# A change to a kernel

A Trainium2 kernel in raw Bass. Each change is traced through the code before it is run; then its result is given, and at the end why.

## The inputs

From the reference program:

~~~python
kernel_name = 'mk_xattn_ffn_d1_seqx_r4_0ca18f'
~~~

The reference program's inputs, by name, type and shape:

~~~text
x: float32 [16, 128, 1024]
ctx_4096: float32 [16, 128, 1024]
L0_xattn_Wq: float32 [512, 128]
L0_xattn_Wk: float32 [512, 128]
L0_xattn_Wv: float32 [512, 128]
L0_xattn_Wo: float32 [128, 512]
L0_xattn_bo: float32 [128]
L0_xattn_g: float32 [1, 128, 1]
L0_ffn_Wq: float32 [64, 1024]
L0_ffn_Wr: float32 [48, 64]
L0_ffn_aux_keys: float32 [256, 64]
L0_ffn_aux_values: float32 [256, 1024]
L0_ffn_Wvd: float32 [64, 1024]
L0_ffn_Wvu: float32 [1024, 64]
L0_ffn_Wu1: float32 [256, 1024]
L0_ffn_bu1: float32 [256]
L0_ffn_Wu2: float32 [1, 256]
L0_ffn_bu2: float32 [1]
L0_ffn_gate_w1: float32 []
L0_ffn_gate_bias: float32 []
L0_ffn_log_rel: float32 [256]
~~~

## The kernel

This version passes the check below. Parts that the changes do not touch are left out, as marked.

~~~python
import concourse.bass as bass
from concourse import mybir
from contextlib import ExitStack
F32 = mybir.dt.float32
F32R = mybir.dt.float32r
ALU = mybir.AluOpType
ACT = mybir.ActivationFunctionType
AX = mybir.AxisListType.X
P = 128
B = 16
C = 128
N = 1024
H, DH = 8, 64
HD = H * DH
T = HD // P
J = N // P
HALF = N // 2
PAIR = 2 * H
EARLY = 8
YB = 4
BY_VECTOR = 4
BLK = 32
QUAD = P // BLK
MOVED = 16 * QUAD * QUAD
LN_EPS = 1e-5
NORM_FLOOR = 1e-24
BOT, RDIM, NSLOT, TOPK, VB = 64, 48, 256, 8, 64
UH = N // 4
UQ = UH + BOT
NEG = -3.0e38
TAU_LOW, TAU_HIGH, EARLY_EXIT = 0.5, 2.0, 0.05
def wait(engine, sem, value):
    if value > 0:
        engine.wait_ge(sem, value)
def place(h):
    return (h % 2) * (H // 2) + h // 2
def attention_ffn_kernel(nc, x, ctx_rows, ctx_cols, WqT_raw, WkT_raw, Wv_rows, WoT_rows, bo_row, g_col, Wuq_cols,
# ... lines 38 to 40 left out
    with ctx:
        def sb(name, shape, dt=F32, scope=ctx):
            return scope.enter_context(nc.sbuf_tensor(name, shape, dt))
        def sem(name):
            return ctx.enter_context(nc.semaphore(name))
        X = sb("x_all", [P, B, N])
# ... lines 47 to 52 left out
        VV = sb("VV", [P, NSLOT // P, P])
# ... lines 54 to 85 left out
        kt = sb("kt", [P, T, N], scope=att)
# ... lines 87 to 89 left out
        ekT = sb("ekT", [P, T, QUAD, J * BLK], scope=att)
        ctxT = sb("ctxT", [P, 2, J, C], scope=att)
        g_sb = sb("g_sb", [P, HD], scope=att)
        U = sb("U", [P, H, C], scope=att)
# ... lines 94 to 99 left out
        valuesT = stage2[:, 0:2 * N].rearrange("p (j s) -> p j s", j=J)
        WvdT = stage2[:, 2 * N:2 * N + HD].rearrange("p (j d) -> p j d", j=J)
# ... lines 102 to 145 left out
        def ps(name, shape):
            return ctx.enter_context(nc.psum_tensor(name, shape, F32))
# ... lines 148 to 151 left out
        ob = ps("ob", [P, HALF])
        slot = [k_slot, q_slot]
        def k_psum(b, i):
            return q_slot if b == 0 and i % 2 else k_slot
        def unit_psum(b):
            return gm if b < EARLY else turn[:, b % 2 * HALF:(b % 2 + 1) * HALF]
        def early_step(b, i):
            return 4 * (b - B - 1) + i
# ... lines 160 to 162 left out
        def score_psum(b):
            return k_slot[:, b * HALF:(b + 1) * HALF] if b < 2 else small[b % 2]
        def query_psum(b):
            return q_slot[:, b % 2 * HALF:b % 2 * HALF + P] if b >= B - 2 else small[b % 2][:, 0:P]
        def queries(b):
            if b == B:
                return range(B - 2, B)
            return range(2 * (b - EARLY - 1), 2 * (b - EARLY))
        def last_parts(b):
            return [slice(0, HALF), slice(HALF, N)] if b == B - 1 else [slice(0, N)]
# ... lines 173 to 192 left out
        u_done = sem("u_done")
        vv_prod = sem("vv_prod")
        vv_copied = sem("vv_copied")
        rk_prod = sem("rk_prod")
        rk_copied = sem("rk_copied")
        b1_prod = sem("b1_prod")
# ... lines 199 to 206 left out
        x_hi = sem("x_hi")
        x_split = sem("x_split")
        ctx_hi_done = sem("ctx_hi_done")
        ctx_lo_done = sem("ctx_lo_done")
        k_prod = sem("k_prod")
        k_max = sem("k_max")
        k_exp = sem("k_exp")
        k_T = sem("k_T")
        k_moved = [sem(f"k_moved{k}") for k in range(2)]
        krec_done = sem("krec_done")
        kscale_done = sem("kscale_done")
        g_prod = sem("g_prod")
        g_copied = sem("g_copied")
        m_prod = sem("m_prod")
        mt_copied = sem("mt_copied")
        mt_biased = sem("mt_biased")
        q_prod = sem("q_prod")
        q_max = sem("q_max")
        q_sub = sem("q_sub")
# ... lines 226 to 286 left out
        wrec_done = sem("wrec_done")
        oscale_done = sem("oscale_done")
        y_ready = sem("y_ready")
        y_last = sem("y_last")
        block = ctx.enter_context(nc.Block())
        PERIODS = B + 3
        TABLES, FFN_DMAS = 5, 5
        def has(b):
            return 0 <= b < B
        @block.sync
        def _(sp):
            def load_ctx(b):
                wait(sp, ctx_hi_done, b)
                wait(sp, ctx_lo_done, b)
                sp.dma_start(ctx_in[:, :], ctx_rows[b]).then_inc(ctx_loaded, 16)
            def load_ctxT(b):
                wait(sp, g_prod, 2 * (b - 1))
                sp.dma_start(ctxT[:, b % 2, :, :], ctx_cols[b]).then_inc(ctxT_in[b % 2], 16)
            def load_x(b):
                sp.dma_start(X[:, b, :], x[b]).then_inc(x_in[b % 2], 16)
            def move_k(b, half):
                sp.wait_ge(k_T, 4 * b + 2 * half + 2)
                wait(sp, g_prod, 2 * (b - 1) + half + 1)
                for q in range(QUAD):
                    for a in range(QUAD):
                        sp.dma_start(ekT[q * BLK:(q + 1) * BLK, 2 * half:2 * half + 2, a, :],
                                     kt[a * BLK:(a + 1) * BLK, 2 * half:2 * half + 2,
                                        q * J * BLK:(q + 1) * J * BLK]).then_inc(k_moved[half], 16)
            sp.dma_start(WkT_in, WkT_raw).then_inc(k_weights_in, 16)
            load_ctx(0)
            load_x(0)
            sp.dma_start(WqT_in, WqT_raw).then_inc(q_weights_in, 16)
            sp.dma_start(Wv_in, Wv_rows).then_inc(head_weights_in, 16)
            sp.dma_start(WoT_in, WoT_rows).then_inc(head_weights_in, 16)
            load_ctxT(0)
            load_ctx(1)
            load_x(1)
            sp.dma_start(ident[:, :], identity).then_inc(ident_in, 16)
            sp.dma_start(bo_bc[:, :], bo_row.broadcast_to([P, C])).then_inc(side_in, 16)
            sp.dma_start(g_in[:, :], g_col).then_inc(side_in, 16)
            load_ctxT(1)
            for b in range(B):
                if 2 <= b + 1 < B:
                    load_x(b + 1)
                move_k(b, 0)
                if b >= 2:
                    load_ctxT(b)
                if 2 <= b + 2 < B:
                    load_ctx(b + 2)
                move_k(b, 1)
            for half in range(2):
                sp.wait_ge(k_moved[half], MOVED * B)
            sp.dma_start(Wuq_in[:, :, :], Wuq_cols).then_inc(wuq_in, 16)
            sp.dma_start(bu1[:, :], bu1_row.broadcast_to([P, UH])).then_inc(ffn_in, 16)
            sp.wait_ge(q_prod, 4 * B)
            sp.wait_ge(g_prod, 2 * B)
            sp.wait_ge(m_prod, B)
            for src, dst in ((Wu2_row.broadcast_to([P, UH]), Wu2[:, :]),
                             (bu2_row.broadcast_to([P, 1]), bu2[:, :]),
                             (gate_w_row.broadcast_to([P, 1]), gate_w[:, :]),
                             (gate_b_row.broadcast_to([P, 1]), gate_b[:, :])):
                sp.dma_start(dst, src).then_inc(ffn_in, 16)
            sp.dma_start(WvuT_in[:, :], WvuT_raw).then_inc(wvu_in, 16)
            for b in range(B - BY_VECTOR):
                sp.wait_ge(y_ready, b + 1)
                sp.dma_start(out[b], y_out[:, b % YB, :]).then_inc(out_stored[b % YB], 16)
            parts = 0
            for b in range(B - BY_VECTOR, B):
                for cols in last_parts(b):
                    parts += 1
                    sp.wait_ge(y_last, parts)
                    sp.dma_start(out[b][:, cols], y_out[:, b % YB, cols]).then_inc(out_stored[b % YB], 16)
            for k in range(YB):
                sp.wait_ge(out_stored[k], 16 * (B // YB + (k == YB - 1)))
        @block.tensor
        def _(pe):
            def product(dst, lhs, rhs):
                nc.tensor.matmul(dst, lhs[0], rhs[0], start=True, stop=False)
                nc.tensor.matmul(dst, lhs[1], rhs[0], start=False, stop=False)
                return nc.tensor.matmul(dst, lhs[0], rhs[1], start=False, stop=True)
            def k_tile(b, i):
                pe.wait_ge(ctx_lo_done, b + 1)
                wait(pe, k_exp, 4 * b + i - (b == 0))
                for n in range(2):
                    cols = slice(n * HALF, (n + 1) * HALF)
                    last = product(k_psum(b, i)[:, cols], [w[:, i * P:(i + 1) * P] for w in WkT],
                                   [ctx_hi[:, b % 2, cols], ctx_lo[:, b % 2, cols]])
                last.then_inc(k_prod, 1)
            def q_pair(b, i):
                pe.wait_ge(x_split, b + 1)
                wait(pe, q_sub, 4 * b + i)
                for n in range(2):
                    rows = slice((2 * i + n) * P, (2 * i + n + 1) * P)
                    last = product(q_slot[:, n * HALF:(n + 1) * HALF],
                                   [xn_hi[:, b % 2, rows], xn_lo[:, b % 2, rows]], [w[:, :] for w in WqT])
                last.then_inc(q_prod, 1)
            def q_turn(b, i):
                pe.wait_ge(q_mul, 4 * b + i + 1)
                for t in range(T):
                    for n in range(2):
                        last = nc.tensor.transpose(turn[:, (2 * t + n) * P:(2 * t + n + 1) * P],
                                                   qs_sb[:, i % 2, n * HALF + t * P:n * HALF + (t + 1) * P],
                                                   ident[:, :])
                last.then_inc(q_T, 1)
            def g_part(b, half, js):
                if js[0] == 0:
                    pe.wait_ge(k_moved[half], MOVED * (b + 1))
                    if half == 0:
                        pe.wait_ge(ctxT_in[b % 2], 16 * (b // 2 + 1))
                        wait(pe, mt_copied, b)
                cols = slice(half * 2 * P, (half + 1) * 2 * P)
                for j in js:
                    last = nc.tensor.matmul(gm[:, cols], ctxT[:, b % 2, j, :], ekT[:, 2 * half:2 * half + 2, :, j * BLK:(j + 1) * BLK],
                                            start=(j == 0), stop=(j == J - 1))
                if js[-1] == J - 1:
                    last.then_inc(g_prod, 1)
            def m_product(b):
                pe.wait_ge(g_copied, b + 1)
                for h in range(H):
                    r = DH * (h % 2)
                    last = nc.tensor.matmul(gm[r:r + DH, (h // 2) * C:(h // 2 + 1) * C],
                                            g_sb[:, h * DH:(h + 1) * DH], U[:, place(h), :], start=True, stop=True)
                last.then_inc(m_prod, 1)
            def o_pair(b, i):
# ... lines 411 to 417 left out
                for j in (2 * i, 2 * i + 1):
                    for t in range(T):
                        last = nc.tensor.matmul(ob[:, (j % 4) * C:(j % 4 + 1) * C],
                                                q_hd[:, t, j * P:(j + 1) * P], mt_sb[:, b % 2, t, :],
                                                start=(t == 0), stop=(t == T - 1))
                last.then_inc(o_prod, 1)
            def o_turn(b):
                pe.wait_ge(o_scaled, b + 1)
                for j in range(J):
                    last = nc.tensor.transpose(turn[:, j * P:(j + 1) * P], o_sb[:, b % 2, j, :], ident[:, :])
                last.then_inc(o_T, 1)
            def head_products():
                pe.wait_ge(head_weights_in, 16 * 2)
                for h in range(H):
                    r = DH * (h % 2)
                    last = nc.tensor.matmul(turn[:, place(h) * C:(place(h) + 1) * C], Wv_in[r:r + DH, h // 2, :],
                                            WoT_in[r:r + DH, h // 2, :], start=True, stop=True)
                last.then_inc(u_prod, 1)
            def value_products():
                pe.wait_ge(table_in, 16 * TABLES)
                for s in range(NSLOT // P):
                    for j in range(J):
                        last = nc.tensor.matmul(ob[:, s * VB:(s + 1) * VB], valuesT[:, j, s * P:(s + 1) * P],
                                                WvdT[:, j, :], start=(j == 0), stop=(j == J - 1))
                last.then_inc(vv_prod, 1)
                nc.tensor.matmul(ob[0:RDIM, NSLOT:2 * NSLOT], WrT, keysT, start=True, stop=True).then_inc(rk_prod, 1)
            def score_product():
                pe.wait_ge(vv_copied, 1)
                pe.wait_ge(rk_copied, 1)
                nc.tensor.matmul(ob[0:BOT, 0:NSLOT], Wr_in, rkT, start=True, stop=True).then_inc(b1_prod, 1)
            def h_transpose(b, k):
                pe.wait_ge(h_done, b + 1)
                wait(pe, hT_hi_done, b - 1)
                wait(pe, hT_lo_done, b - 1)
                for j in range(J):
                    last = nc.tensor.transpose(slot[k][:, j * P:(j + 1) * P], hbuf[:, k, j * P:(j + 1) * P],
                                               ident[:, :])
                last.then_inc(h_T, 1)
            def hidden_products(b, k):
                pe.wait_ge(hT_hi_done, b + 1)
                pe.wait_ge(hT_lo_done, b + 1)
                before = b if b < EARLY else b - 1
                wait(pe, units_biased, before)
                wait(pe, rows_copied, before)
                dst = unit_psum(b)
                for j in range(J):
                    for n, (a, c) in enumerate(((0, 0), (1, 0), (0, 1))):
                        last = nc.tensor.matmul(dst[:, 0:UQ], hT[a][:, k, j, :], WuqT[c][:, j, :],
                                                start=(j == 0 and n == 0), stop=(j == J - 1 and n == 2))
                last.then_inc(units_prod, 1)
            def query_transpose(b, k):
                pe.wait_ge(rows_copied, max(b, EARLY - 1) + 1)
                wait(pe, query_done, b - 1)
                nc.tensor.transpose(query_psum(b), q_rows[:, b, :], ident[:, :]).then_inc(rows_T, 1)
            def score(b):
                pe.wait_ge(query_done, b + 1)
                if b >= 4:
                    pe.wait_ge(masked, b - 1)
                nc.tensor.matmul(score_psum(b), query[:, b, :], scoreB[:, :], start=True, stop=True).then_inc(scores, 1)
            def hidden_step(b):
                if b == EARLY + 5:
                    pe.wait_ge(logsum_done, 1)
                    pe.wait_ge(query_done, 2 * (b - EARLY - 1))
                    nc.tensor.matmul(logtotal_psum, ones[:, :], logsum[:, :], start=True, stop=True).then_inc(logtotal, 1)
                if b + 1 < B:
                    if b == 0:
# ... lines 484 to 514 left out
            def take_turn(user, b, i=0):
                if used:
                    before, n = used.pop()
                    pe.wait_ge(copies[before][0], n)
                used.append((user, copies[user][1] * b + i + 1))
            pe.wait_ge(k_weights, 2)
            for b in range(PERIODS):
                p, o, e = b - 1, b - 2, b - 3
                for i in range(4):
                    if has(b):
                        k_tile(b, i)
                    qb, qi = (p, i - 2) if i >= 2 else (o, i + 2)
                    if has(qb):
                        if qb == 0 and qi == 0:
                            pe.wait_ge(u_done, 1)
                            pe.wait_ge(ident_in, 16)
                        take_turn(q_turn, qb, qi)
                        q_turn(qb, qi)
                    if has(p):
                        if p == 0 and i == 0:
                            pe.wait_ge(q_weights, 2)
                            pe.wait_ge(k_exp, 4)
                        q_pair(p, i)
                        if p == 0 and i == 1:
                            g_part(p, 0, range(0, 8))
                        if p == 0 and i == 3:
                            g_part(p, 1, range(0, 8))
                        if p > 0 and i == 0:
                            g_part(p, 0, range(0, 4))
                        if p > 0 and i == 1:
                            g_part(p, 0, range(4, 8))
                        if p > 0 and i == 2:
                            g_part(p, 1, range(0, 8))
                        if i == 3:
                            m_product(p)
                    if has(e) and i == 2:
                        take_turn(o_turn, e)
                        o_turn(e)
                    if has(o):
                        o_pair(o, i)
                    if b == 0 and i == 3:
                        head_products()
                    if b == 1 and i == 2:
                        value_products()
                    if b == 1 and i == 3:
                        score_product()
                    if b == B and i == 3:
                        pe.wait_ge(k_exp, 4 * B)
                        h_transpose(0, 0)
                    if early_step(b, i) >= 0:
                        hidden_step(early_step(b, i))
            for b in range(EARLY, B + 1):
                hidden_step(b)
            def w_transpose(b, k):
                pe.wait_ge(w_done, b + 1)
                wait(pe, wT_copied, b)
                for s in range(NSLOT // P):
                    last = nc.tensor.transpose(w_psum[:, s * C:(s + 1) * C], w_sb[:, k, s * P:(s + 1) * P],
                                               ident[:, :])
                last.then_inc(w_T, 1)
            def z_product(b, k):
                pe.wait_ge(wT_copied, b + 1)
                wait(pe, z_split, b)
                for s in range(NSLOT // P):
                    last = nc.tensor.matmul(z_psum, VV[:, s, :], wT[:, k, s, :], start=(s == 0),
                                            stop=(s == NSLOT // P - 1))
                last.then_inc(z_prod, 1)
            def f_product(b, k):
# ... lines 583 to 609 left out
        def _(act):
            def ctx_high(b):
                act.wait_ge(ctx_loaded, 16 * (b + 1))
                wait(act, k_prod, 4 * (b - 1))
                nc.scalar.copy(ctx_hi[:, b % 2, :], ctx_in[:, :]).then_inc(ctx_hi_done, 1)
            def x_layernorm(b):
                act.wait_ge(x_rstd, b + 1)
                act.wait_ge(x_nb, b + 1)
                wait(act, x_split, b)
                nc.scalar.activation(xn[:, :], X[:, b, :], ACT.Identity, bias=nb[:, :],
                                     scale=rstd[:, :]).then_inc(x_norm, 1)
            def x_high(b):
                act.wait_ge(x_norm, b + 1)
                wait(act, q_prod, 4 * (b - 1))
                nc.scalar.copy(xn_hi[:, b % 2, :], xn[:, :]).then_inc(x_hi, 1)
            def k_exponential(b, i):
                act.wait_ge(k_max, 4 * b + i + 1)
                wait(act, k_T, 4 * b + i - 1)
                wait(act, krec_done, b - 1)
                nc.scalar.activation(ek[:, i % 2, :], k_psum(b, i)[:, :], ACT.Exp, bias=nkm[:, i:i + 1],
                                     accum_out=ksum[:, b % 2, i:i + 1]).then_inc(k_exp, 1)
            def g_copy(b):
                act.wait_ge(g_prod, 2 * (b + 1))
                wait(act, m_prod, b)
                nc.scalar.copy(g_sb[:, :], gm[:, :]).then_inc(g_copied, 1)
            def q_exponential(b, i):
                act.wait_ge(q_sub, 4 * b + i + 1)
                nc.scalar.activation(qs_sb[:, i % 2, :], qs_sb[:, i % 2, :], ACT.Exp).then_inc(q_exp, 1)
            def q_copy(b, i):
                act.wait_ge(q_T, 4 * b + i + 1)
                wait(act, o_prod, 4 * (b - 1) + i + 1)
                nc.scalar.copy(q_hd[:, :, 2 * i * P:2 * (i + 1) * P],
                               turn[:, :].rearrange("p (t n) -> p t n", t=T)).then_inc(q_copied, 1)
            def o_copy(b, half):
                act.wait_ge(o_prod, 4 * b + 2 * (half + 1))
                wait(act, o_T, b - 1)
                wait(act, l2_sum, 2 * b)
                nc.scalar.copy(o_sb[:, b % 2, 4 * half:4 * half + 4, :],
                               ob[:, :].rearrange("p (j c) -> p j c", c=C)).then_inc(o_copied, 1)
            def o_square(b, half):
                act.wait_ge(o_copied, 2 * b + half + 1)
                wait(act, rn_pow, b)
                wait(act, o_T, b)
# ... lines 653 to 656 left out
            def mt_scale(b):
                act.wait_ge(m_prod, b + 1)
                act.wait_ge(kscale_done, b + 1)
                wait(act, o_prod, 4 * (b - 1))
                for t in range(T):
                    last = nc.scalar.mul(mt_sb[:, b % 2, t, :], gm[:, t * C:(t + 1) * C], kscale[:, t:t + 1])
                last.then_inc(mt_copied, 1)
            def h_scale(b, k):
                act.wait_ge(nb2_done, b + 1)
                wait(act, h_T, b - 1)
                wait(act, y_done, b - 1)
                nc.scalar.activation(hbuf[:, k, :], X[:, b, :], ACT.Identity, bias=nb2[:, b, :],
                                     scale=rstd2[:, b, :]).then_inc(h_done, 1)
            def hT_high(b, k):
                act.wait_ge(h_T, b + 1)
                wait(act, units_prod, b - 1)
                nc.scalar.copy(hT[0][:, k, :, :], slot[k][:, :].rearrange("p (j c) -> p j c", j=J)).then_inc(hT_hi_done, 1)
            def unit_gelu(b, k):
                act.wait_ge(units_biased, b + 1)
                nc.scalar.activation(units[:, k, :], units[:, k, :], ACT.Gelu_apprx_tanh).then_inc(gelu_done, 1)
            def unit_sum(b, k):
                act.wait_ge(gelu_weighted, b + 1)
                nc.scalar.activation(units[:, k, :], units[:, k, :], ACT.Identity,
                                     accum_out=learned[:, b, :]).then_inc(learned_done, 1)
# ... lines 681 to 694 left out
                if 0 < b < B:
                    unit_sum(b - 1, (b - 1) % 2)
            for weights, raw, come, done in ((WkT, WkT_in, k_weights_in, k_weights),
                                             (WqT, WqT_in, q_weights_in, q_weights)):
                act.wait_ge(come, 16)
                nc.scalar.copy(weights[0][:, :], raw).then_inc(done, 1)
                if weights is WkT:
                    ctx_high(0)
            x_layernorm(0)
            x_high(0)
            for b in range(PERIODS):
                p, o, e = b - 1, b - 2, b - 3
                for i in range(4):
                    if i == 0 and has(o):
                        mt_scale(o)
                    if i == 0 and has(e):
                        o_copy(e, 1)
                    if i == 2 and has(o):
                        o_copy(o, 0)
                    qb, qi = (p, i - 1) if i else (o, 3)
                    if has(qb):
                        q_exponential(qb, qi)
                    if has(b):
                        k_exponential(b, i)
                    if i == 1 and has(b + 1):
                        ctx_high(b + 1)
                    qb, qi = (p, i - 2) if i >= 2 else (o, i + 2)
                    if has(qb):
                        if qb == 0 and qi == 0:
                            act.wait_ge(k_weights, 2)
                            act.wait_ge(q_weights, 2)
                        q_copy(qb, qi)
                    if i == 0 and has(e):
                        o_square(e, 1)
                    if i == 3 and has(o):
                        o_square(o, 0)
                    if i == 1 and 0 < b < B:
                        x_layernorm(b)
                    if i == 2:
                        if has(p) and p > 0:
                            g_copy(p)
                        if 0 < b < B:
                            x_high(b)
                    if b == 1 and i == 0:
                        act.wait_ge(u_prod, 1)
                        nc.scalar.copy(U[:, :, :].rearrange("p h c -> p (h c)"), turn[:, :]).then_inc(u_done, 1)
                    if b == 1 and i == 3:
                        g_copy(0)
                        act.wait_ge(vv_prod, 1)
                        nc.scalar.copy(VV[:, :, :].rearrange("p s (r d) -> p s r d", d=VB),
                                       ob[:, 0:2 * VB].rearrange("p (s d) -> p s d", d=VB).unsqueeze(2).broadcast_to(
                                           [P, NSLOT // P, P // VB, VB])).then_inc(vv_copied, 1)
                        act.wait_ge(rk_prod, 1)
                        nc.scalar.copy(rkT, ob[0:RDIM, NSLOT:2 * NSLOT]).then_inc(rk_copied, 1)
                        act.wait_ge(score_zeros, 1)
                        nc.scalar.mul(scoreB[0:BOT, NSLOT:2 * NSLOT], keysT,
                                      float(BOT) ** -0.5).then_inc(score_ready, 1)
                    if b == 2 and i == 0:
                        act.wait_ge(b1_prod, 1)
                        nc.scalar.mul(scoreB[0:BOT, 0:NSLOT], ob[0:BOT, 0:NSLOT],
                                      float(RDIM) ** -0.5).then_inc(score_ready, 1)
                    if b == B and i == 2:
                        act.wait_ge(wuq_in, 16)
                        nc.scalar.copy(WuqT[0][:, :, :], Wuq_in[:, :, :]).then_inc(wuq_hi, 1)
                    if b == B and i == 3:
                        for half in range(2):
                            act.wait_ge(k_moved[half], MOVED * B)
                        h_scale(0, 0)
                        h_scale(1, 1)
                    if early_step(b, i) >= 0:
                        hidden_step(early_step(b, i))
            for b in range(EARLY, B + 1):
                hidden_step(b)
            def softmax_exp(b, k):
                act.wait_ge(logits_ready, b + 1)
                wait(act, w_T, b - 1)
                nc.scalar.activation(w_sb[:, k, :], logits[:, k, :], ACT.Exp, bias=nlmax[:, k:k + 1],
                                     accum_out=wsum[:, b, :]).then_inc(w_done, 1)
            def wT_copy(b, k):
                act.wait_ge(w_T, b + 1)
                wait(act, z_prod, b - 1)
                nc.scalar.copy(wT[:, k, :, :].rearrange("p s c -> p (s c)"), w_psum).then_inc(wT_copied, 1)
            def zT_copy(b, k):
                act.wait_ge(z_prod, b + 1)
                wait(act, f_prod, b - 1)
                nc.scalar.copy(zT[:, k, :], z_psum).then_inc(z_copied, 1)
            def f_scale(b, k):
                act.wait_ge(oscale_done, b // 2 + 1)
                act.wait_ge(f_prod, b + 1)
                wait(act, out_stored[b % YB], 16 * (b // YB))
                nc.scalar.mul(y_out[:, b % YB, :], slot[k][:, :], oscale[:, b, :]).then_inc(f_scaled, 1)
# ... lines 786 to 805 left out
        def _(pool):
            def ctx_low(b):
                pool.wait_ge(ctx_hi_done, b + 1)
                nc.gpsimd.tensor_tensor(ctx_lo[:, b % 2, :], ctx_in[:, :], ctx_hi[:, b % 2, :].bitcast(F32),
                                        ALU.subtract).then_inc(ctx_lo_done, 1)
            def rstd_pow(b):
                pool.wait_ge(x_mv, b + 1)
                wait(pool, x_norm, b)
                wait(pool, x_nb, b)
                nc.gpsimd.tensor_scalar(ve[:, :], mv1[:, 1:2], LN_EPS, None, ALU.add).then_inc(x_ve, 1)
                pool.wait_ge(x_ve, b + 1)
                nc.gpsimd.tensor_tensor(rstd[:, :], ve[:, :], half_neg[:, 0:1], ALU.pow).then_inc(x_rstd, 1)
            def x_low(b):
                pool.wait_ge(x_hi, b + 1)
                nc.gpsimd.tensor_tensor(xn_lo[:, b % 2, :], xn[:, :], xn_hi[:, b % 2, :].bitcast(F32),
                                        ALU.subtract).then_inc(x_split, 1)
            def q_scale(b, i):
                pool.wait_ge(q_rec, 4 * b + i + 1)
                e = qs_sb[:, i % 2, :].rearrange("p (m d) -> p m d", d=DH)
                nc.gpsimd.tensor_tensor(e, e, qrec[:, i % 2, :].unsqueeze(2).broadcast_to([P, PAIR, DH]),
                                        ALU.mult).then_inc(q_mul, 1)
            def mt_bias(b):
                pool.wait_ge(mt_copied, b + 1)
                pool.wait_ge(bo_halved, 1)
                nc.gpsimd.tensor_tensor(mt_sb[:, b % 2, 0, :], mt_sb[:, b % 2, 0, :], bo_bc[:, :],
                                        ALU.add).then_inc(mt_biased, 1)
            def norm_scale(b):
                pool.wait_ge(l2_sum, 2 * (b + 1))
                nc.gpsimd.tensor_scalar(l2c[:, :], l2[:, :], NORM_FLOOR, None, ALU.max).then_inc(l2_clamped, 1)
                pool.wait_ge(l2_clamped, b + 1)
                nc.gpsimd.tensor_tensor(rn[:, :], l2c[:, :], half_neg[:, 0:J], ALU.pow).then_inc(rn_pow, 1)
                pool.wait_ge(rn_pow, b + 1)
                nc.gpsimd.tensor_tensor(o_sb[:, b % 2, :, :], o_sb[:, b % 2, :, :],
                                        rn[:, :].unsqueeze(2).broadcast_to([P, J, C]), ALU.mult).then_inc(o_scaled, 1)
            def rstd2_pow(b):
                pool.wait_ge(mv2_done, b + 1)
                nc.gpsimd.tensor_scalar(ve2[:, :], mv2[:, b, 1:2], LN_EPS, None, ALU.add).then_inc(ve2_done, 1)
                pool.wait_ge(ve2_done, b + 1)
                nc.gpsimd.tensor_tensor(rstd2[:, b, :], ve2[:, :], half_neg[:, 0:1], ALU.pow).then_inc(rstd2_done, 1)
            def hidden_sum(b):
                pool.wait_ge(h_done, b + 1)
                nc.gpsimd.tensor_tensor(X[:, b, :], X[:, b, :], hbuf[:, b % 2, :], ALU.add).then_inc(y_done, 1)
            nc.gpsimd.memset(half_neg[:, :], -0.5).then_inc(consts, 1)
            nc.gpsimd.memset(ones[:, :], 1.0).then_inc(consts, 1)
            pool.wait_ge(consts, 2)
            nc.gpsimd.memset(scoreB[BOT:P, :], 0.0).then_inc(score_zeros, 1)
            pool.wait_ge(score_zeros, 1)
            rstd_pow(0)
            x_low(0)
            ctx_low(1)
            nc.gpsimd.dma_start(valuesT, values_cols).then_inc(table_in, 16)
            nc.gpsimd.dma_start(WvdT, Wvd_cols).then_inc(table_in, 16)
            nc.gpsimd.dma_start(keysT, keysT_raw).then_inc(table_in, 16)
            nc.gpsimd.dma_start(WrT, WrT_raw).then_inc(table_in, 16)
            nc.gpsimd.dma_start(Wr_in, Wr_raw).then_inc(table_in, 16)
            for n in range(2):
                nc.gpsimd.dma_start(scoreB[BOT:BOT + 1, n * NSLOT:(n + 1) * NSLOT], log_rel_row).then_inc(log_rel_in, 16)
            for b in range(PERIODS):
                p, o, e = b - 1, b - 2, b - 3
                for i in range(4):
                    if i == 0 and has(o):
                        mt_bias(o)
                    qb, qi = (p, i - 1) if i else (o, 3)
                    if has(qb):
                        q_scale(qb, qi)
# ... lines 871 to 873 left out
                        rstd2_pow(e - 1)
                    if i == 1 and b > 0 and has(b + 1):
                        ctx_low(b + 1)
                    if i == 1 and has(e):
                        norm_scale(e)
                    if i == 3 and 0 < b < B:
                        x_low(b)
                    if b == B and i == 3:
                        for half in range(2):
                            pool.wait_ge(k_moved[half], MOVED * B)
                        nc.gpsimd.memset(q_rows[:, :, BOT:P], 1.0).then_inc(query_ones, 1)
                    if early_step(b, i) >= 0:
                        hidden_sum(early_step(b, i))
            rstd2_pow(B - 1)
            def output_scale(b):
                pool.wait_ge(wrec_done, b // 2 + 1)
                pool.wait_ge(gate_done, 1)
                nc.gpsimd.tensor_tensor(oscale[:, b:b + 2, :], wrec[:, b:b + 2, :], gate[:, b:b + 2, :],
                                        ALU.mult).then_inc(oscale_done, 1)
            for b in range(EARLY, B):
                hidden_sum(b)
                if b == EARLY + 2:
                    pool.wait_ge(wvu_hi, 1)
                    nc.gpsimd.tensor_tensor(WvuT_lo[:, :], WvuT_in[:, :], WvuT_hi[:, :].bitcast(F32),
                                            ALU.subtract).then_inc(wvu_lo, 1)
            output_scale(0)
            for b in range(B - BY_VECTOR):
                if b % 2 == 0:
                    output_scale(b + 2)
                pool.wait_ge(f_scaled, b + 1)
                pool.wait_ge(y_done, b + 1)
                nc.gpsimd.tensor_tensor(y_out[:, b % YB, :], y_out[:, b % YB, :], X[:, b, :],
                                        ALU.add).then_inc(y_ready, 1)
            output_scale(B - 2)
        @block.vector
        def _(dve):
            V = nc.vector
            def x_statistics(b):
                dve.wait_ge(x_in[b % 2], 16 * (b // 2 + 1))
                for s in range(2):
                    V.bn_stats(st1[:, 6 * s:6 * s + 6], X[:, b, s * HALF:(s + 1) * HALF]).then_inc(x_stats, 1)
                dve.wait_ge(x_stats, 2 * (b + 1))
                wait(dve, x_nb, b)
                wait(dve, x_rstd, b)
                V.bn_aggr(mv1[:, :], st1[:, :]).then_inc(x_mv, 1)
            def x_bias(b):
                dve.wait_ge(x_rstd, b + 1)
                wait(dve, x_norm, b)
                V.scalar_tensor_tensor(nb[:, :], mv1[:, 0:1], -1.0, rstd[:, :], ALU.mult,
                                       ALU.mult).then_inc(x_nb, 1)
            def k_maximum(b, i):
                dve.wait_ge(k_prod, 4 * b + i + 1)
                V.tensor_reduce(nkm[:, i:i + 1], k_psum(b, i)[:, :], AX, ALU.max, negate=True).then_inc(k_max, 1)
            def k_turn(b, i):
                dve.wait_ge(k_exp, 4 * b + i + 1)
                wait(dve, k_moved[i // 2], MOVED * b)
                V.transpose(kt[:, i, :], ek[:, i % 2, :]).then_inc(k_T, 1)
            def k_scale(b):
                dve.wait_ge(k_exp, 4 * (b + 1))
                V.reciprocal(krec[:, :], ksum[:, b % 2, :]).then_inc(krec_done, 1)
                dve.wait_ge(krec_done, b + 1)
                wait(dve, mt_copied, b)
                V.tensor_scalar_mul(kscale[:, :], krec[:, :], float(DH) ** -0.5).then_inc(kscale_done, 1)
            def q_shift(b, i):
                n = 4 * b + i
# ... lines 939 to 955 left out
            def residual(b):
                dve.wait_ge(o_T, b + 1)
                V.scalar_tensor_tensor(X[:, b, :], turn[:, :], gs[:, :], X[:, b, :], ALU.mult,
                                       ALU.add).then_inc(x1_done, 1)
# ... lines 960 to 966 left out
            def scale_bias(b):
                dve.wait_ge(rstd2_done, b + 1)
                dve.wait_ge(mv2_done, b + 1)
                V.scalar_tensor_tensor(nb2[:, b, :], mv2[:, b, 0:1], -1.0, rstd2[:, b, :], ALU.mult,
                                       ALU.mult).then_inc(nb2_done, 1)
            def hT_low(b, k):
                dve.wait_ge(hT_hi_done, b + 1)
                wait(dve, units_prod, b - 1)
                V.tensor_tensor(hT[1][:, k, :, :], slot[k][:, :].rearrange("p (j c) -> p j c", j=J),
                                hT[0][:, k, :, :].bitcast(F32), ALU.subtract).then_inc(hT_lo_done, 1)
            def unit_bias(b, k):
                dve.wait_ge(units_prod, b + 1)
                wait(dve, learned_done, b - 1)
                V.tensor_tensor(units[:, k, :], unit_psum(b)[:, 0:UH], bu1[:, :], ALU.add).then_inc(units_biased, 1)
            def query_rows(b):
                V.tensor_copy(q_rows[:, b, 0:BOT], unit_psum(b)[:, UH:UQ]).then_inc(rows_copied, 1)
            def query_copy(b, k):
                dve.wait_ge(rows_T, b + 1)
                V.tensor_copy(query[:, b, :], query_psum(b)).then_inc(query_done, 1)
            def unit_weights(b, k):
                dve.wait_ge(gelu_done, b + 1)
                V.tensor_tensor(units[:, k, :], units[:, k, :], Wu2[:, :], ALU.mult).then_inc(gelu_weighted, 1)
# ... lines 989 to 1008 left out
            def gate_value():
                dve.wait_ge(gate_tanh, 2)
                V.tensor_scalar(ga[:, :], gb[:, :], 0.5, 0.5, ALU.mult, ALU.add).then_inc(gate_step, 1)
                dve.wait_ge(gate_step, 4)
                V.scalar_tensor_tensor(gate[:, :, 0], ga[:, :], EARLY_EXIT, ga[:, :], ALU.is_ge,
                                       ALU.mult).then_inc(gate_done, 1)
            def top_max(b):
                dve.wait_ge(scores, b + 1)
                V.max(top8[:, b % 2, :], score_psum(b)[:, 0:NSLOT]).then_inc(top_step, 1)
            def top_replace(b):
                dve.wait_ge(top_step, 2 * b + 1)
                wait(dve, outside_done, b)
                V.match_replace(replaced[:, :], top8[:, b % 2, :], score_psum(b)[:, 0:NSLOT], NEG).then_inc(top_step, 1)
            def top_mask(b):
                dve.wait_ge(top_step, 2 * b + 2)
                wait(dve, masked, b)
                V.tensor_tensor(outside[:, :], replaced[:, :], score_psum(b)[:, 0:NSLOT],
                                ALU.is_equal).then_inc(outside_done, 1)
            def top_logits(b):
                dve.wait_ge(outside_done, b + 1)
                wait(dve, w_done, b - 1)
                V.scalar_tensor_tensor(logits[:, b % 2, :], outside[:, :], NEG, score_psum(b)[:, NSLOT:2 * NSLOT],
                                       ALU.mult, ALU.add).then_inc(masked, 1)
            def logit_max(b):
                dve.wait_ge(masked, b + 1)
                V.tensor_reduce(nlmax[:, b % 2:b % 2 + 1], logits[:, b % 2, :], AX, ALU.max,
                                negate=True).then_inc(logits_ready, 1)
            def weight_reciprocal(b):
                dve.wait_ge(w_done, b + 2)
                V.reciprocal(wrec[:, b:b + 2, :], wsum[:, b:b + 2, :]).then_inc(wrec_done, 1)
            def z_low(b, k):
                dve.wait_ge(z_copied, b + 1)
                V.tensor_tensor(zT[VB:P, k, :], z_psum[VB:P, :], zT[VB:P, k, :].bitcast(F32),
                                ALU.subtract).then_inc(z_split, 1)
            def finish(b, k):
                dve.wait_ge(oscale_done, b // 2 + 1)
                dve.wait_ge(f_prod, b + 1)
                dve.wait_ge(y_done, b + 1)
                wait(dve, out_stored[b % YB], 16 * (b // YB))
                for cols in last_parts(b):
                    V.scalar_tensor_tensor(y_out[:, b % YB, cols], slot[k][:, cols], oscale[:, b, :], X[:, b, cols],
                                           ALU.mult, ALU.add).then_inc(y_last, 1)
            def hidden_step(b):
                if b == 0:
                    dve.wait_ge(ffn_in, 16 * FFN_DMAS)
                    for half in range(2):
                        dve.wait_ge(k_moved[half], MOVED * B)
                    hT_low(0, 0)
                if b + 1 < B:
                    hT_low(b + 1, (b + 1) % 2)
                if b == B - 1:
                    top_max(0)
                    top_replace(0)
                    for n in queries(b):
                        query_copy(n, n % 2)
                    top_mask(0)
# ... lines 1065 to 1083 left out
            def weights_low(weights, raw, done):
                dve.wait_ge(done, 1)
                V.tensor_tensor(weights[1][:, :], raw, weights[0][:, :].bitcast(F32), ALU.subtract).then_inc(done, 1)
            weights_low(WkT, WkT_in, k_weights)
            dve.wait_ge(ctx_hi_done, 1)
            V.tensor_tensor(ctx_lo[:, 0, :], ctx_in[:, :], ctx_hi[:, 0, :].bitcast(F32),
                            ALU.subtract).then_inc(ctx_lo_done, 1)
            x_statistics(0)
            weights_low(WqT, WqT_in, q_weights)
            x_bias(0)
            for b in range(PERIODS):
                p, o, e = b - 1, b - 2, b - 3
                for i in range(4):
                    kb, ki = (b, i - 1) if i else (p, 3)
                    if has(kb):
                        k_turn(kb, ki)
                    if has(b):
                        k_maximum(b, i)
                    qb, qi = (p, i - 1) if i else (o, 3)
                    if has(qb):
                        q_reciprocal(qb, qi)
                    if i == 0 and 0 < b < B:
                        x_statistics(b)
                    if i == 1:
                        if has(p):
                            k_scale(p)
# ... lines 1110 to 1171 left out
INPUTS = ["x", "ctx_4096", "L0_xattn_Wq", "L0_xattn_Wk", "L0_xattn_Wv", "L0_xattn_Wo", "L0_xattn_bo", "L0_xattn_g",
# ... lines 1173 to 1177 left out
    def tiles(m):
        return m.reshape(-1, P, m.shape[1]).transpose(1, 0, 2)
    def row(name):
        return a[name].reshape(1, -1)
# ... lines 1182 to 1207 left out
def kernel(**inputs):
# ... lines 1209 to 1213 left out
    aps = {n: nc.dram_tensor(n, a.shape, mybir.dt.from_np(a.dtype), kind="ExternalInput").ap()
           for n, a in arrays.items()}
    out = nc.dram_tensor("out", (B, C, N), F32, kind="ExternalOutput").ap()
# ... lines 1217 to 1220 left out
~~~

## The check

Each version is built for the chip and then run in the instruction-level simulator with its race detector on. The run must end, and the outputs must be finite and agree with the reference within bounds. A version can fail by a data race, a semaphore race, a deadlock, NaN or inf, wrong values, a read of memory that it has not written, or a refusal by the build. The simulator fills memory that was never written with NaN and refuses most reads of bytes that still belong to an earlier tile.

## Change 1, to the kernel above

~~~diff
--- before.py
+++ after.py
@@ -213,6 +213,7 @@
         k_exp = sem("k_exp")
         k_T = sem("k_T")
         k_moved = [sem(f"k_moved{k}") for k in range(2)]
+        k_moved_first = [sem(f"k_moved_first{k}") for k in range(2)]
         krec_done = sem("krec_done")
         kscale_done = sem("kscale_done")
         g_prod = sem("g_prod")
@@ -293,6 +294,8 @@
         TABLES, FFN_DMAS = 5, 5
         def has(b):
             return 0 <= b < B
+        def moved(b):
+            return MOVED * b - MOVED // 2 if b else 0
         @block.sync
         def _(sp):
             def load_ctx(b):
@@ -308,7 +311,7 @@
                 sp.wait_ge(k_T, 4 * b + 2 * half + 2)
                 wait(sp, g_prod, 2 * (b - 1) + half + 1)
                 for q in range(QUAD):
-                    for a in range(QUAD):
+                    for a in range(QUAD // 2 if b == 0 else QUAD):
                         sp.dma_start(ekT[q * BLK:(q + 1) * BLK, 2 * half:2 * half + 2, a, :],
                                      kt[a * BLK:(a + 1) * BLK, 2 * half:2 * half + 2,
                                         q * J * BLK:(q + 1) * J * BLK]).then_inc(k_moved[half], 16)
@@ -335,7 +338,7 @@
                     load_ctx(b + 2)
                 move_k(b, 1)
             for half in range(2):
-                sp.wait_ge(k_moved[half], MOVED * B)
+                sp.wait_ge(k_moved[half], moved(B))
             sp.dma_start(Wuq_in[:, :, :], Wuq_cols).then_inc(wuq_in, 16)
             sp.dma_start(bu1[:, :], bu1_row.broadcast_to([P, UH])).then_inc(ffn_in, 16)
             sp.wait_ge(q_prod, 4 * B)
@@ -390,7 +393,9 @@
                 last.then_inc(q_T, 1)
             def g_part(b, half, js):
                 if js[0] == 0:
-                    pe.wait_ge(k_moved[half], MOVED * (b + 1))
+                    pe.wait_ge(k_moved[half], moved(b + 1))
+                    if b == 0:
+                        pe.wait_ge(k_moved_first[half], MOVED // 2)
                     if half == 0:
                         pe.wait_ge(ctxT_in[b % 2], 16 * (b // 2 + 1))
                         wait(pe, mt_copied, b)
@@ -433,13 +438,13 @@
                     last = nc.tensor.matmul(turn[:, place(h) * C:(place(h) + 1) * C], Wv_in[r:r + DH, h // 2, :],
                                             WoT_in[r:r + DH, h // 2, :], start=True, stop=True)
                 last.then_inc(u_prod, 1)
-            def value_products():
+            def value_products(s):
                 pe.wait_ge(table_in, 16 * TABLES)
-                for s in range(NSLOT // P):
-                    for j in range(J):
-                        last = nc.tensor.matmul(ob[:, s * VB:(s + 1) * VB], valuesT[:, j, s * P:(s + 1) * P],
-                                                WvdT[:, j, :], start=(j == 0), stop=(j == J - 1))
+                for j in range(J):
+                    last = nc.tensor.matmul(ob[:, s * VB:(s + 1) * VB], valuesT[:, j, s * P:(s + 1) * P],
+                                            WvdT[:, j, :], start=(j == 0), stop=(j == J - 1))
                 last.then_inc(vv_prod, 1)
+            def router_product():
                 nc.tensor.matmul(ob[0:RDIM, NSLOT:2 * NSLOT], WrT, keysT, start=True, stop=True).then_inc(rk_prod, 1)
             def score_product():
                 pe.wait_ge(vv_copied, 1)
@@ -523,6 +528,9 @@
                 for i in range(4):
                     if has(b):
                         k_tile(b, i)
+                    if b == 1 and i == 1:
+                        value_products(1)
+                        router_product()
                     qb, qi = (p, i - 2) if i >= 2 else (o, i + 2)
                     if has(qb):
                         if qb == 0 and qi == 0:
@@ -535,15 +543,13 @@
                             pe.wait_ge(q_weights, 2)
                             pe.wait_ge(k_exp, 4)
                         q_pair(p, i)
-                        if p == 0 and i == 1:
-                            g_part(p, 0, range(0, 8))
-                        if p == 0 and i == 3:
-                            g_part(p, 1, range(0, 8))
+                        if p == 0 and i == 0:
+                            value_products(0)
                         if p > 0 and i == 0:
                             g_part(p, 0, range(0, 4))
-                        if p > 0 and i == 1:
-                            g_part(p, 0, range(4, 8))
-                        if p > 0 and i == 2:
+                        if i == 1:
+                            g_part(p, 0, range(4 if p > 0 else 0, 8))
+                        if i == 2:
                             g_part(p, 1, range(0, 8))
                         if i == 3:
                             m_product(p)
@@ -555,8 +561,6 @@
                     if b == 0 and i == 3:
                         head_products()
                     if b == 1 and i == 2:
-                        value_products()
-                    if b == 1 and i == 3:
                         score_product()
                     if b == B and i == 3:
                         pe.wait_ge(k_exp, 4 * B)
@@ -701,7 +705,12 @@
                 if weights is WkT:
                     ctx_high(0)
             x_layernorm(0)
+            k_exponential(0, 0)
+            ctx_high(1)
+            k_exponential(0, 1)
             x_high(0)
+            k_exponential(0, 2)
+            k_exponential(0, 3)
             for b in range(PERIODS):
                 p, o, e = b - 1, b - 2, b - 3
                 for i in range(4):
@@ -714,9 +723,9 @@
                     qb, qi = (p, i - 1) if i else (o, 3)
                     if has(qb):
                         q_exponential(qb, qi)
-                    if has(b):
+                    if 0 < b < B:
                         k_exponential(b, i)
-                    if i == 1 and has(b + 1):
+                    if i == 1 and 0 < b and has(b + 1):
                         ctx_high(b + 1)
                     qb, qi = (p, i - 2) if i >= 2 else (o, i + 2)
                     if has(qb):
@@ -731,16 +740,15 @@
                     if i == 1 and 0 < b < B:
                         x_layernorm(b)
                     if i == 2:
-                        if has(p) and p > 0:
+                        if has(p):
                             g_copy(p)
                         if 0 < b < B:
                             x_high(b)
                     if b == 1 and i == 0:
                         act.wait_ge(u_prod, 1)
                         nc.scalar.copy(U[:, :, :].rearrange("p h c -> p (h c)"), turn[:, :]).then_inc(u_done, 1)
-                    if b == 1 and i == 3:
-                        g_copy(0)
-                        act.wait_ge(vv_prod, 1)
+                    if b == 1 and i == 1:
+                        act.wait_ge(vv_prod, NSLOT // P)
                         nc.scalar.copy(VV[:, :, :].rearrange("p s (r d) -> p s r d", d=VB),
                                        ob[:, 0:2 * VB].rearrange("p (s d) -> p s d", d=VB).unsqueeze(2).broadcast_to(
                                            [P, NSLOT // P, P // VB, VB])).then_inc(vv_copied, 1)
@@ -749,7 +757,7 @@
                         act.wait_ge(score_zeros, 1)
                         nc.scalar.mul(scoreB[0:BOT, NSLOT:2 * NSLOT], keysT,
                                       float(BOT) ** -0.5).then_inc(score_ready, 1)
-                    if b == 2 and i == 0:
+                    if b == 1 and i == 3:
                         act.wait_ge(b1_prod, 1)
                         nc.scalar.mul(scoreB[0:BOT, 0:NSLOT], ob[0:BOT, 0:NSLOT],
                                       float(RDIM) ** -0.5).then_inc(score_ready, 1)
@@ -758,7 +766,7 @@
                         nc.scalar.copy(WuqT[0][:, :, :], Wuq_in[:, :, :]).then_inc(wuq_hi, 1)
                     if b == B and i == 3:
                         for half in range(2):
-                            act.wait_ge(k_moved[half], MOVED * B)
+                            act.wait_ge(k_moved[half], moved(B))
                         h_scale(0, 0)
                         h_scale(1, 1)
                     if early_step(b, i) >= 0:
@@ -850,14 +858,23 @@
             pool.wait_ge(consts, 2)
             nc.gpsimd.memset(scoreB[BOT:P, :], 0.0).then_inc(score_zeros, 1)
             pool.wait_ge(score_zeros, 1)
+            def move_k(half):
+                pool.wait_ge(k_T, 2 * half + 2)
+                for q in range(QUAD):
+                    for a in range(QUAD // 2, QUAD):
+                        nc.gpsimd.dma_start(ekT[q * BLK:(q + 1) * BLK, 2 * half:2 * half + 2, a, :],
+                                            kt[a * BLK:(a + 1) * BLK, 2 * half:2 * half + 2,
+                                               q * J * BLK:(q + 1) * J * BLK]).then_inc(k_moved_first[half], 16)
             rstd_pow(0)
-            x_low(0)
-            ctx_low(1)
             nc.gpsimd.dma_start(valuesT, values_cols).then_inc(table_in, 16)
             nc.gpsimd.dma_start(WvdT, Wvd_cols).then_inc(table_in, 16)
             nc.gpsimd.dma_start(keysT, keysT_raw).then_inc(table_in, 16)
             nc.gpsimd.dma_start(WrT, WrT_raw).then_inc(table_in, 16)
             nc.gpsimd.dma_start(Wr_in, Wr_raw).then_inc(table_in, 16)
+            ctx_low(1)
+            x_low(0)
+            for half in range(2):
+                move_k(half)
             for n in range(2):
                 nc.gpsimd.dma_start(scoreB[BOT:BOT + 1, n * NSLOT:(n + 1) * NSLOT], log_rel_row).then_inc(log_rel_in, 16)
             for b in range(PERIODS):
@@ -880,7 +897,7 @@
                         x_low(b)
                     if b == B and i == 3:
                         for half in range(2):
-                            pool.wait_ge(k_moved[half], MOVED * B)
+                            pool.wait_ge(k_moved[half], moved(B))
                         nc.gpsimd.memset(q_rows[:, :, BOT:P], 1.0).then_inc(query_ones, 1)
                     if early_step(b, i) >= 0:
                         hidden_sum(early_step(b, i))
@@ -926,7 +943,9 @@
                 V.tensor_reduce(nkm[:, i:i + 1], k_psum(b, i)[:, :], AX, ALU.max, negate=True).then_inc(k_max, 1)
             def k_turn(b, i):
                 dve.wait_ge(k_exp, 4 * b + i + 1)
-                wait(dve, k_moved[i // 2], MOVED * b)
+                wait(dve, k_moved[i // 2], moved(b))
+                if b == 1:
+                    dve.wait_ge(k_moved_first[i // 2], MOVED // 2)
                 V.transpose(kt[:, i, :], ek[:, i % 2, :]).then_inc(k_T, 1)
             def k_scale(b):
                 dve.wait_ge(k_exp, 4 * (b + 1))
@@ -1052,7 +1071,7 @@
                 if b == 0:
                     dve.wait_ge(ffn_in, 16 * FFN_DMAS)
                     for half in range(2):
-                        dve.wait_ge(k_moved[half], MOVED * B)
+                        dve.wait_ge(k_moved[half], moved(B))
                     hT_low(0, 0)
                 if b + 1 < B:
                     hT_low(b + 1, (b + 1) % 2)
@@ -1091,13 +1110,17 @@
             x_statistics(0)
             weights_low(WqT, WqT_in, q_weights)
             x_bias(0)
+            k_maximum(0, 0)
+            for i in range(1, 4):
+                k_maximum(0, i)
+                k_turn(0, i - 1)
             for b in range(PERIODS):
                 p, o, e = b - 1, b - 2, b - 3
                 for i in range(4):
                     kb, ki = (b, i - 1) if i else (p, 3)
-                    if has(kb):
+                    if has(kb) and b > 0:
                         k_turn(kb, ki)
-                    if has(b):
+                    if 0 < b < B:
                         k_maximum(b, i)
                     qb, qi = (p, i - 1) if i else (o, 3)
                     if has(qb):
~~~

### Trace

1. Hunks in order.
- New semaphores `k_moved_first[0..1]`; helper `moved(b) = MOVED*b - MOVED//2`, 0 at b = 0.
- Sync `move_k`: for b = 0 only a = 0, 1. The final wait becomes `moved(B)`.
- PE `g_part`: waits `moved(b + 1)`, plus `k_moved_first` at b = 0.
- `value_products(s)` is split per s, `vv_prod` rises once per s, and `router_product` is separate (bank `ob`).
- PE order in period 1: value 0 at i=0, value 1 and router at i=1, `g_part(0,1)` at i=2, `score_product` at i=2.
- ACT: the four `k_exponential(0, i)` and `ctx_high(1)` move ahead of the loop; `g_copy(0)` moves to i=2; the VV/rkT copies move to i=1; the `scoreB` copy moves to (1, 3).
- Pool: table DMAs come earlier; `ctx_low(1)` precedes `x_low(0)`; Pool moves a = 2, 3 of batch 0.
- DVE: `k_turn` waits are adjusted; `k_maximum(0, *)` and `k_turn(0, 0..2)` move ahead of the loop.

2. Counts. MOVED = 16·4·4 = 256. Sync's batch 0 sends 4·2 = 8 DMAs per half, 128 = `moved(1)`. Pool sends 8 per half, 128 = `MOVED // 2`. Batch 1 brings `k_moved` to 384 = `moved(2)`, a middle batch 7 gives 1920 = `moved(8)`, and the last gives 128 + 15·256 = 3968 = `moved(16)`. Each wait asks for the full count, as the Trainium skill's DMA page requires for landed data.

3. Could a later DMA fill an earlier wait? `move_k(1, 0)` needs `k_T` 6 and `g_prod` 1. `g_prod` 1 follows `g_part(0, 0)`, which already waited for 128. `k_turn(1, 0)` and `k_turn(1, 1)` wait for 128 before `k_T` can be 6. `k_moved_first` is raised by Pool's DMAs alone, once per half. No ambiguous wait.

4. Reuse of `kt` and `ekT`. Pool's reads of `kt` follow `pool.wait_ge(k_T, 2 * half + 2)`. DVE overwrites `kt` in `k_turn(1, i)` after `k_moved` 128 and `k_moved_first` 128 of that half. `ekT` is read by `g_part(0, half)` after both waits; the next writer waits `g_prod`. Sync and Pool write different `a` slices. Ordered.

5. Start-up, run by hand.
- DVE: WkT low, ctx_lo 0, x statistics, WqT low, x_bias, max 0, max 1, turn 0, max 2, turn 1, max 3, turn 2.
- ACT: layernorm 0, exp 0, ctx_high 1, exp 1, x_high 0, exp 2, exp 3.
- PE: tiles 0 and 1 need no exp; tile 2 needs `k_exp` 1 and tile 3 needs 2.

Exp 2 needs `k_T` 1 (turn 0, which needs exp 0), and exp 3 needs `k_T` 2. Every predecessor sits earlier. `ctx_high(1)` needs `load_ctx(1)`, gated by ctx_hi 1 and ctx_lo 1, both early. No cycle here.

6. Does Pool block itself? `move_k(1)` needs `k_T` 4, which is `k_turn(0, 3)` at DVE period 1, i=0, needing only `k_exp` 4. `x_low(0)` and `ctx_low(1)`, needed by `q_pair(0,0)` and `k_tile(1,0)`, precede it on Pool. It clears.

7. Period 1 across engines. ACT i=1 waits `vv_prod` 2, given at PE i=1. PE's `score_product` at i=2 waits `vv_copied` and `rk_copied`, given at ACT i=1. ACT's `g_copy(0)` at i=2 waits `g_prod` 2, given at PE i=2 before `score_product`; `m_product(0)` at i=3 follows `g_copied`. U is read there, and `u_done` was waited on at `q_turn(0, 0)`. No cycle among printed lines.

8. Table DMAs now precede `x_low(0)`, dropping the implied wait on `x_hi`. They still follow `rstd_pow(0)`, hence `x_mv` 1. Whether `stage2` shares bytes with the Wq staging is in lines left out; nothing can be concluded.

9. Bank `ob` and the removed block. Before, ACT ran `g_copy(0)` and then `act.wait_ge(vv_prod, 1)`. `g_copy(0)` waits `g_prod` 2. PE gave that at i=3, after `value_products` and the router matmul at i=2. The skill's TensorE page says matmuls complete in program order, so the router write was finished before the VV copy read `ob`.

10. What orders them now? PE i=1: k_tile(1,1), value 1 (`vv_prod` = 2), then at once `nc.tensor.matmul(ob[0:RDIM, NSLOT:2 * NSLOT], WrT, keysT, ...)`. ACT i=1: `act.wait_ge(vv_prod, NSLOT // P)`, then the copy reading `ob[:, 0:2 * VB]`. `rk_prod` is waited on only after that copy. ACT's earlier waits at i=1 reach back to `k_prod` 6 (k_tile(1,1)), before the router. `g_copy(0)` is now later, at i=2. So no chain joins the router write to the VV read.

11. Do they touch the same memory? Byte ranges differ: columns 256–511 of partitions 0–47 against columns 0–127 of all partitions. But `ob` is [128, 512] fp32, 2 KiB, one bank, and quadrants 0 and 1 are shared. The skill's PSUM page says a TensorE write and a ScalarE read in one bank and quadrant collide even at disjoint columns, and asks for guards by bank and quadrant. It is therefore an unordered bank conflict.

12. Does timing usually hide it? ACT first performs exp(1,1), ctx_high(2) and x_layernorm(1), while PE needs only a short run of matmuls, so overlap is unlikely in time. A detector that goes by ordering would report it; one that compares bytes, or actual overlap, would not.

13. The rest of `ob`: `score_product` waits both copies, and the `scoreB` copy waits `b1_prod`. `o_pair`'s waits are partly left out. The two value groups use start flags one after the other and neither is resumed, so no sum is lost.

14. Weighing: counts, slots, start-up order and period 1 hold. The sole fault found is the lost `g_prod` 2 wait ahead of the VV copy, leaving the router write and the copy unordered in one bank. The forecast is a race by bank conflict, with real doubt because the columns are disjoint and the timing is roomy.

Verdict before the run: it fails with a data race (chance of passing: 46 in 100).

### Result

The version failed with a data race.

~~~text
PsumBankConflict: PSUM bank conflict (core 0): Activation READ(ob) and the earlier PE WRITE(ob) both use PSUM bank 7, partitions 0-31, and nothing orders them: the earlier instruction is PE instruction #67 and engine Activation is only synchronized with PE instructions through #66.
Prior Instruction I-844 :  PE Matmult out=[dt.float32@ob_set+256:[[512, 48], [1, 256]]] in=[dt.float32@x_all_set+14848:[[16384, 64], [1, 256]], dt.float32@x_all_set+15360:[[16384, 64], [1, 48]]] start_tensor_calc=True stop_tensor_calc=True tile_size=(64, 64) tile_position=(0, 0)  update:S[rk_prod]++1
Current Instruction I-4698 : ACT TensorCopy wait:S[vv_prod]>=2 out=[dt.float32@VV_set:[[256, 128], [1, 256]]] in=[dt.float32@ob_set:[[512, 128], [64, 2], [0, 2], [1, 64]]]  update:S[vv_copied]++1
~~~

## Trying a fix

Step 10 found this fault: Activation has seen PE only through #66, the last value matmul (`vv_prod` 2), while #67 is the router matmul raising `rk_prod`. Both touch bank 7, partitions 0-31. The repair must make ACT wait for `rk_prod` before the VV copy.

~~~diff
--- before.py
+++ after.py
@@ -750,8 +750,8 @@
                     if b == 1 and i == 1:
                         act.wait_ge(vv_prod, NSLOT // P)
+                        act.wait_ge(rk_prod, 1)
                         nc.scalar.copy(VV[:, :, :].rearrange("p s (r d) -> p s r d", d=VB),
                                        ob[:, 0:2 * VB].rearrange("p (s d) -> p s d", d=VB).unsqueeze(2).broadcast_to(
                                            [P, NSLOT // P, P // VB, VB])).then_inc(vv_copied, 1)
-                        act.wait_ge(rk_prod, 1)
                         nc.scalar.copy(rkT, ob[0:RDIM, NSLOT:2 * NSLOT]).then_inc(rk_copied, 1)
                         act.wait_ge(score_zeros, 1)
~~~

With `rk_prod` awaited first, both ACT reads of `ob` follow all earlier PE writes there, and `score_product` still waits for both copies. No cycle arises: PE issues the router matmul straight after `value_products(1)`, with no wait between. The remaining risk is a second fault hidden by the first, in the unprinted waits of `o_pair` or in `g_copy(0)` at its new place. The printed waits give no sign of one, so a pass is likely. Chance of passing: 87 in 100.

The patched version passed the check.

The pass confirms that the `rk_prod` wait closes the reported conflict and that the simulator reports no second fault; the patched version was not run on a chip. The patch cures the fault. It gives up only the VV copy running beside the router matmul, which was itself the conflict, and keeps every move of the change. The wait need not stand on ACT, as the try said it must: `pe.wait_ge(vv_copied, 1)` on PE ahead of `router_product()` would also order the two accesses, though that version was not run.

## Why change 1 failed

The rule that decides the case is that two engines on one PSUM bank and quadrant must be ordered, whichever columns they use; it comes from the Trainium skill's page "PSUM — Partial Sum Buffer".

Before the change the VV copy stood after `g_copy(0)`, and PE gave that call's `g_prod` 2 after the router matmul. The change put the copy at i == 1 and `g_copy(0)` at i == 2. If the accesses overlap on a chip, the page gives `PSUM_COLLISION`, status 1004 and wrong read data; whether they overlap in time is not shown.

The trace in hindsight. The forecast was right. Steps 9 to 11 decided it and hold. The result settles step 12's doubt: the checker goes by ordering at bank level, so disjoint columns did not help. Step 12's "overlap is unlikely in time" is a timing guess that no run tested. Step 8 rested on left-out lines; the operands printed in the message put `WrT` and `keysT` inside `x_all`, and the patched version shows no race from the earlier table DMAs in the simulator. Step 13 left `o_pair` open, which the patched version also clears there.

To carry over. When a change moves a PSUM evacuation ahead of another wait on the same engine, check that what remains still orders it against every other engine's access to that bank and quadrant, at other columns too, including a matmul issued just after the semaphore's producer.
